# A change to a kernel

A Trainium2 kernel in raw Bass. Each change is traced through the code before it is run; then its result is given, and at the end why.

## The inputs

The reference program's inputs, by name, type and shape:

~~~text
x: float32 [16, 56, 128]
ctx_1024: float32 [16, 1500, 128]
L0_attn_Wqk_t: float32 [128, 128]
L0_attn_Wv_t: float32 [128, 128]
L0_attn_Wo_t: float32 [128, 128]
L0_attn_tau_t: float32 [16, 1, 1]
L0_attn_Wqk_c: float32 [128, 128]
L0_attn_Wv_c: float32 [128, 128]
L0_attn_Wo_c: float32 [128, 128]
L0_attn_tau_c: float32 [8, 1, 1]
L0_attn_ln1_w: float32 [128]
L0_attn_ln1_b: float32 [128]
L0_attn_ln2_w: float32 [128]
L0_attn_ln2_b: float32 [128]
L0_attn_gamma1: float32 [128]
L0_attn_gamma2: float32 [128]
L0_xattn_wq: float32 [128, 128]
L0_xattn_bq: float32 [128]
L0_xattn_wk: float32 [128, 128]
L0_xattn_bk: float32 [128]
L0_xattn_wv: float32 [128, 128]
L0_xattn_bv: float32 [128]
L0_xattn_wo: float32 [128, 128]
L0_xattn_bo: float32 [128]
L0_ffn_gate_w: float32 [8, 128]
L0_ffn_wg: float32 [8, 512, 128]
L0_ffn_wu: float32 [8, 512, 128]
L0_ffn_wd: float32 [8, 128, 512]
~~~

## The kernel

This version passes the check below. Parts that the changes do not touch are left out, as marked.

~~~python
from contextlib import ExitStack
import numpy as np
import concourse.bass as bass
from concourse import mybir
F32 = mybir.dt.float32
F32R = mybir.dt.float32r
ALU = mybir.AluOpType
ACT = mybir.ActivationFunctionType
AX = mybir.AxisListType
B, N, D, S = 16, 56, 128, 1500
H, DH = 16, 8
CH, CD = 8, 16
# ... lines 13 to 15 left out
PITCH = 64
HQ = H * N
# ... lines 18 to 25 left out
GROUPS = H // GH
SHIFT_ROW = 3 * GH * DH
BLOCK = 32
BLOCKS = D // BLOCK
OFF_BLOCK = 1e30
MATS = ["Wqk_t", "Wv_t", "Wo_t", "Wqk_c", "Wv_c", "Wo_c", "wq", "wk", "wv", "wo0", "wo1", "wo2", "wo3"]
# ... lines 32 to 44 left out
def shape_constants():
    row = np.arange(128)
    ident = np.eye(128)
    head = (row[:, None] // DH == np.arange(H)[None, :]) * 1.0
# ... lines 49 to 51 left out
    before = np.broadcast_to((np.arange(E)[None, :] < np.arange(E)[:, None]) * 1.0, (128, E, E)).reshape(128, -1)
    parts = {"ident": ident, "den": den, "block": block,
             "ones": np.ones((128, 128)), "head": head, "quarter": quarter, "before": before}
# ... lines 55 to 60 left out
def build(nc, x_in, ctx_in, mats_in, rows_in, cols_in, gate_in, consts_in, const_at, wgu_in, wd_in, out):
    ctx = ExitStack()
    with ctx:
# ... lines 64 to 67 left out
        PS = ctx.enter_context(nc.psum_tensor("PS", [128, 8, 512], F32))
        X = sb("X", [128, PAIRS, D])
        mats = sb("mats", [128, len(MATS), D])
        rows = sb("rows", [128, len(ROWS), D])
# ... lines 72 to 74 left out
        MAT = {n: mats[:, k, :] for k, n in enumerate(MATS)}
        ROW = {n: rows[:, k, :] for k, n in enumerate(ROWS)}
        COL = {n: cols[:, k:k + 1] for k, n in enumerate(COLS)}
        C = {n: consts[:, a:a + w] for n, (a, w) in const_at.items()}
# ... lines 79 to 85 left out
        T = sb("T", [128, PAIRS * 128])
        Tb = T[:, :].rearrange("p (b n) -> p b n", n=PITCH)
# ... lines 88 to 117 left out
        def power(pool, number, dst, factor, added, pairs=slice(0, PAIRS)):
# ... lines 119 to 122 left out
        def layernorm_power(pool, number, pairs=slice(0, PAIRS)):
# ... lines 124 to 141 left out
        values = sb("values", [KR, 2, KT, H // 2, 32])
# ... lines 143 to 159 left out
        def project_keys(pe, b, j, u, c, bank=MISC):
            if c == 0:
                pe.wait_ge(ctx_loaded[j], 16 * (u + 1))
            nc.tensor.matmul(bank[:, 0:KW], MAT["wk"], ctxT[:, j, KW * c:KW * c + KW], start=True, stop=True
                             ).then_inc(k_projected, 1)
        def project_values(pe, b, j, u, c, bank=MISC):
            if c == 0:
                pe.wait_ge(ctx_loaded[j], 16 * (u + 1))
            for t in range(4):
                k0 = KR * (4 * c + t)
                last = nc.tensor.matmul(bank[0:KR, 128 * t:128 * t + 128], ctxT[:, j, k0:k0 + KR], MAT["wv"],
                                        start=True, stop=True)
            last.then_inc(v_projected, 1)
        def first_keys(pe):
            for c in range(KC):
                if c > 0:
                    pe.wait_ge(k_ready, c)
                project_keys(pe, 0, 0, 0, c)
        def read_keys(act, b, j, u, c, bank=MISC):
            if later(b, 1):
                act.wait_ge(k_lo_ready, KC * (b - 1) + c + 1)
            act.wait_ge(k_projected, KC * b + c + 1)
            k = slice(KW * c, KW * c + KW)
            if c == 0 and later(b, 2):
                act.wait_ge(stack_loaded[j], 16 * STACK_DMAS * u)
                act.wait_ge(max_scored, QT7 * KC * (b - 1))
            nc.scalar.activation(k_hi[:, j, k], bank[:, 0:KW], ACT.Identity, bias=COL["bk"]).then_inc(k_hi_ready, 1)
            nc.scalar.activation(k_full[:, k], bank[:, 0:KW], ACT.Identity, bias=COL["bk"]).then_inc(k_ready, 1)
        def split_keys(pool, b, j, u):
            if later(b, 2):
                pool.wait_ge(stack_loaded[j], 16 * STACK_DMAS * u)
            for c in range(KC):
                pool.wait_ge(k_ready, KC * b + c + 1)
                k = slice(KW * c, KW * c + KW)
                nc.gpsimd.tensor_tensor(k_lo[:, j, k], k_full[:, k], k_hi[:, j, k].bitcast(F32), ALU.subtract
                                        ).then_inc(k_lo_ready, 1)
        def read_values(dve, b, j, c, bank=MISC):
            dve.wait_ge(v_projected, KC * b + c + 1)
            if c == 0 and later(b, 2):
                dve.wait_ge(pv_done, KT * (b - 1))
            nc.vector.tensor_tensor(
                values[:, j, 4 * c:4 * c + 4, :, 0:2 * DH],
                bank[0:KR, :].rearrange("p (t g d) -> p t g d", t=4, g=H // 2),
                ROW["bv"][0:KR].rearrange("p (g d) -> p g d", g=H // 2).unsqueeze(1)
                .broadcast_to([KR, 4, H // 2, 2 * DH]), ALU.add).then_inc(v_ready, 1)
        GW = GH * N
        PROBS = 3
        s1 = ExitStack()
        def sb1(name, shape, dt=F32):
            return s1.enter_context(nc.sbuf_tensor(name, shape, dt))
        with s1:
# ... lines 211 to 217 stand in the diff
            q_block = sb1("q_block", [128, 2, 2, GW])
            q_square = sb1("q_square", [128, 2, 2, GW])
            T2 = sb1("T2", [128, B, 2, PITCH])
# ... lines 221 to 227 stand in the diff
            gram_left = sb1("gram_left", [128, B, D])
            gram_right = sb1("gram_right", [128, B, D])
            gram = sb1("gram", [128, B, D])
            attn = sb1("attn", [128, B, BLOCK])
            gmin = sb1("gmin", [128, B])
            gsum = sb1("gsum", [128, B])
            z_ready = sem("z_ready")
            y_ready = sem("y_ready")
            y_turned = sem("y_turned")
            y_copied = sem("y_copied")
            coef_ready = sem("coef_ready")
            wo_ready = sem("wo_ready")
            wo_scaled_ready = sem("wo_scaled_ready")
            qk_projected = sem("qk_projected")
            qk_read = sem("qk_read")
            v1_projected = sem("v1_projected")
            v_all_ready = sem("v_all_ready")
            scaled_ready = sem("scaled_ready")
            blocks_dve = sem("blocks_dve")
            blocks_pool = sem("blocks_pool")
            logits_done = sem("logits_done")
            max_done = sem("max_done")
            shifted_ready = sem("shifted_ready")
            exp_ready = sem("exp_ready")
            sum_done = sem("sum_done")
            inverse_done = sem("inverse_done")
            probs_ready = sem("probs_ready")
            turned = sem("turned")
            turned_copied = [sem("turned_copied_0"), sem("turned_copied_1")]
            pv1_done = sem("pv1_done")
            pv1_copied = sem("pv1_copied")
            out1_done = sem("out1_done")
            out1_added = sem("out1_added")
            qkc_projected = sem("qkc_projected")
            squares_ready = sem("squares_ready")
            upper_ready = sem("upper_ready")
            left_copied = sem("left_copied")
            left_filled = sem("left_filled")
            vc_projected = sem("vc_projected")
            vc_ready = sem("vc_ready")
            gram_done = sem("gram_done")
            gram_shift = sem("gram_shift")
            gram_exp = sem("gram_exp")
            gram_ready = sem("gram_ready")
            mixed = sem("mixed")
            mixed_copied = sem("mixed_copied")
            outc_done = sem("outc_done")
            x1_ready = sem("x1_ready")
            HEADS = PS[:, 6, :]
            OUT1 = PS[:, 7, 0:D]
            def batch_block(src, p, e):
                v = src[:, :].rearrange("q (b n) -> q b n", n=PITCH)
                return v[:, bass.ds(2 * p + e, 1), 0:N].broadcast_to([128, GH, N])
            def by_head(tile):
                return tile.rearrange("p (h n) -> p h n", n=N)
            QUARTER_MASK = C["quarter"].unsqueeze(2).broadcast_to([128, GH, N])
            with nc.Block() as block:
# ... lines 285 to 295 left out
                def _(pool):
# ... lines 297 to 304 left out
                    def blocks(p, j):
                        if later(p, 2):
                            pool.wait_ge(logits_done, p - 1)
                        if later(p, 2):
                            for e in range(2):
                                nc.gpsimd.tensor_tensor(by_head(q_block[:, j, e, :]), batch_block(scaled, p, e),
                                                        QUARTER_MASK, ALU.mult)
                        for e in range(2):
                            last = nc.gpsimd.tensor_tensor(by_head(q_square[:, j, e, :]), batch_block(squared, p, e),
                                                           QUARTER_MASK, ALU.mult)
                        last.then_inc(blocks_pool, 1)
                    def scale_probs(p, j):
                        pool.wait_ge(inverse_done, p + 1)
                        tile = by_head(probs[:, p % PROBS, :])
                        nc.gpsimd.tensor_tensor(tile, tile, row_sum[:, j, :].unsqueeze(2).broadcast_to([128, H, N]), ALU.mult
                                                ).then_inc(probs_ready, 1)
                    for p in range(2):
                        blocks(p, p)
                    blocks(2, 0)
                    scale_probs(0, 0)
                    pool.wait_ge(scaled_ready, 2)
                    for p in range(PAIRS):
                        if p + 3 < PAIRS:
                            blocks(p + 3, (p + 1) % 2)
                        if p + 1 < PAIRS:
                            scale_probs(p + 1, (p + 1) % 2)
                    nc.gpsimd.memset(gram_left[:, :, :], -0.5).then_inc(left_filled, 1)
                    pool.wait_ge(left_filled, 1)
                    nc.gpsimd.memset(gram_left[PITCH // 2:PITCH, :, :], 0.0).then_inc(left_filled, 1)
                    pool.wait_ge(left_filled, 2)
                    layernorm_power(pool, 2)
                    pool.wait_ge(y_ready, 4)
                    split_keys(pool, 0, 0, 0)
                @block.scalar
                def _(act):
                    act.wait_ge(eps_added, 1)
                    nc.scalar.activation(gsum[:, 0:1], minus_half[:, 0:1], ACT.Exp)
                    act.wait_ge(consts_loaded, 48)
                    for c in range(2):
                        act.wait_ge(y_turned, c + 1)
                        nc.scalar.activation(T[:, c * 512:(c + 1) * 512], PS[:, c, :], ACT.Identity,
                                             bias=COL["ln1_b"], scale=COL["ln1_w"]).then_inc(y_copied, 1)
                    for c in range(2):
                        act.wait_ge(qk_projected, c + 1)
                        nc.scalar.copy(qkT[:, c * 512:(c + 1) * 512], PS[:, 6 + c, :]).then_inc(qk_read, 1)
                    act.wait_ge(qk_read, 2)
                    def exp(p):
                        act.wait_ge(shifted_ready, p + 1)
                        nc.scalar.activation(probs[:, p % PROBS, :], probs[:, p % PROBS, :], ACT.Exp).then_inc(exp_ready, 1)
                    for p in range(2):
# ... lines 355 to 361 stand in the diff
                        last = nc.scalar.activation(wo_quarter[:, k, :], wo_scaled[:, 0, :], ACT.Copy,
# ... lines 363 to 374 stand in the diff
                                       ).then_inc(pv1_copied, 1)
                    for p in range(PAIRS):
                        copy_turned(p, 0)
                        if p >= 1:
                            copy_heads(p - 1)
                        if p + 2 < PAIRS:
                            exp(p + 2)
                        copy_turned(p, 1)
                    copy_heads(PAIRS - 1)
                    for c in range(KC):
                        read_keys(act, 0, 0, 0, c)
                    for c in range(2):
                        act.wait_ge(y_turned, c + 3)
                        once = PS[:, c, :].rearrange("p (b n) -> p b n", n=PITCH).unsqueeze(2)
                        nc.scalar.activation(T2[:, 8 * c:8 * c + 8, :, :], once.broadcast_to([128, B // 2, 2, PITCH]),
                                             ACT.Identity, bias=COL["ln2_b"], scale=COL["ln2_w"]).then_inc(y_copied, 1)
                    for c in range(4):
                        act.wait_ge(qkc_projected, c + 1)
                        r = slice(PITCH, 2 * PITCH)
                        nc.scalar.activation(gram_right[r, 4 * c:4 * c + 4, :],
                                             PS[r, 2 + c, :].rearrange("p (b d) -> p b d", b=4), ACT.Square
                                             ).then_inc(squares_ready, 1)
                        if c == 0:
                            act.wait_ge(left_filled, 2)
                        if c >= 2:
                            act.wait_ge(upper_ready, c + 1)
                            nc.scalar.copy(gram_left[0:N, 4 * c:4 * c + 4, :],
                                           PS[0:N, 2 + c, :].rearrange("p (b d) -> p b d", b=4)).then_inc(left_copied, 1)
                    for c in range(2):
                        act.wait_ge(vc_projected, c + 1)
                        nc.scalar.copy(qkT[:, c * 512:(c + 1) * 512], PS[:, 6 + c, :]).then_inc(vc_ready, 1)
                    for c in range(2):
                        act.wait_ge(gram_shift, c + 1)
                        part = attn[:, 8 * c:8 * c + 8, :]
                        nc.scalar.activation(part, part, ACT.Exp, scale=-1.0).then_inc(gram_exp, 1)
                    for c in range(2):
                        act.wait_ge(mixed, c + 1)
                        nc.scalar.copy(gram[:, 8 * c:8 * c + 8, :],
                                       PS[:, 2 * c:2 * c + 2, :].rearrange("p a (b d) -> p (a b) d", b=4)
                                       ).then_inc(mixed_copied, 1)
                @block.vector
                def _(dve):
                    step = Steps(dve, dve_steps)
                    steps_of["dve"] = step
                    dve.wait_ge(x_loaded, 16)
                    take_moments(step, X)
                    dve.wait_ge(rstd_ready, 1)
                    normed(Y, X, rstd, y_ready)
                    dve.wait_ge(rstd_ready, 2)
                    normed(Z, X, rstd_once, z_ready)
                    dve.wait_ge(consts_loaded, 48)
                    nc.vector.tensor_scalar(bq_scaled[:, :], COL["bq"], DH ** -0.5, None, ALU.mult)
                    nc.vector.tensor_scalar(coef[:, 0:1], COL["tau_t"], 2.0 / DH ** 0.5, None, ALU.mult)
                    nc.vector.tensor_scalar(coef[:, 1:2], COL["tau_t"], -1.0 / DH ** 0.5, None, ALU.mult)
                    nc.vector.tensor_scalar(coef[:, 2:3], COL["tau_c"], -2.0 / N ** 0.5, None, ALU.mult
                                            ).then_inc(coef_ready, 1)
                    dve.wait_ge(coef_ready, 1)
                    def scale_tokens(c):
                        part = slice(c * 512, (c + 1) * 512)
                        dve.wait_ge(qk_read, c + 1)
                        nc.vector.scalar_tensor_tensor(squared[:, part], qkT[:, part], coef[:, 1:2], qkT[:, part],
                                                       ALU.mult, ALU.mult)
                        nc.vector.tensor_scalar(scaled[:, part], qkT[:, part], coef[:, 0:1], None, ALU.mult
                                                ).then_inc(scaled_ready, 1)
                    scale_tokens(0)
                    def blocks(p, j):
                        for e in range(2):
                            last = nc.vector.tensor_tensor(by_head(q_block[:, j, e, :]), batch_block(scaled, p, e),
                                                           QUARTER_MASK, ALU.mult)
                        last.then_inc(blocks_dve, 1)
                    def by_group(tile):
                        return tile.rearrange("p (g h) -> p g h", g=GROUPS)
                    def shift(p, j):
                        dve.wait_ge(logits_done, p + 1)
                        logits = PS[:, 0:GROUPS, 0:GW].rearrange("p g (h n) -> p g h n", h=GH)
                        nc.vector.tensor_reduce(out=by_group(row_max[:, j, :]), in_=logits, axis=AX.X, op=ALU.max
# ... lines 451 to 457 stand in the diff
                            ).then_inc(shifted_ready, 1)
                    def normalise(p, j):
                        dve.wait_ge(exp_ready, p + 1)
                        tile = by_head(probs[:, p % PROBS, :])
                        nc.vector.tensor_reduce(out=row_sum[:, j, :], in_=tile, axis=AX.X, op=ALU.add).then_inc(sum_done, 1)
                        dve.wait_ge(sum_done, p + 1)
                        nc.vector.reciprocal(row_sum[:, j, :], row_sum[:, j, :]).then_inc(inverse_done, 1)
                    dve.wait_ge(scaled_ready, 1)
                    for p in range(2):
                        blocks(p, p)
                    shift(0, 0)
                    scale_tokens(1)
                    shift(1, 1)
                    dve.wait_ge(weights_loaded, 32)
                    nc.vector.tensor_tensor(wo_scaled[:, 0, :], MAT["Wo_t"], ROW["gamma1"], ALU.mult
                                            ).then_inc(wo_scaled_ready, 1)
                    normalise(0, 0)
                    dve.wait_ge(z_ready, 2)
                    def add_heads(p):
                        dve.wait_ge(out1_done, p + 1)
                        nc.vector.tensor_tensor(Z[:, p, :], Z[:, p, :], OUT1, ALU.add
                                                ).then_inc(out1_added, 1)
                    for p in range(PAIRS):
                        if p + 1 < PAIRS:
                            normalise(p + 1, (p + 1) % 2)
                        if p >= 2:
                            add_heads(p - 2)
                        if p + 2 < PAIRS:
                            shift(p + 2, p % 2)
                        if p + 2 == PAIRS:
                            nc.vector.tensor_tensor(wo_scaled[:, 1, :], MAT["Wo_c"], ROW["gamma2"], ALU.mult
                                                    ).then_inc(wo_scaled_ready, 1)
                    for p in range(PAIRS - 2, PAIRS):
                        add_heads(p)
                    dve.wait_ge(out1_added, PAIRS)
                    layernorm(dve, step, 2, Z, Y, y_ready)
                    step.mark(nc.vector.tensor_tensor(X[:, :, :], X[:, :, :], Z[:, :, :], ALU.add))
                    dve.wait_ge(left_filled, 2)
                    def copy_gram(side, r, c):
                        return nc.vector.tensor_copy(side[0:r, 4 * c:4 * c + 4, :],
                                                     PS[0:r, 2 + c, :].rearrange("p (b d) -> p b d", b=4))
                    for c in range(4):
                        dve.wait_ge(qkc_projected, c + 1)
                        last = copy_gram(gram_right, PITCH, c)
                        if c < 2:
                            last = copy_gram(gram_left, N, c)
                        last.then_inc(upper_ready, 1)
                    half_of = [128, B // 2, BLOCK]
                    mask = C["block"].unsqueeze(1).broadcast_to(half_of)
                    for c in range(2):
                        part, least = attn[:, 8 * c:8 * c + 8, :], gmin[:, 8 * c:8 * c + 8]
                        dve.wait_ge(gram_done, c + 1)
                        step.mark(nc.vector.scalar_tensor_tensor(
                            part, PS[:, c, 0:8 * BLOCK].rearrange("p (b d) -> p b d", d=BLOCK), coef[:, 2:3], mask,
                            ALU.mult, ALU.add))
                        step.wait()
                        step.mark(nc.vector.tensor_reduce(out=least, in_=part, axis=AX.X, op=ALU.min))
                        step.wait()
                        nc.vector.tensor_tensor(part, part, least.unsqueeze(2).broadcast_to(half_of), ALU.subtract
                                                ).then_inc(gram_shift, 1)
                    for c in range(2):
                        part, total = attn[:, 8 * c:8 * c + 8, :], gsum[:, 8 * c:8 * c + 8]
                        dve.wait_ge(gram_exp, c + 1)
                        step.mark(nc.vector.tensor_reduce(out=total, in_=part, axis=AX.X, op=ALU.add))
                        step.wait()
                        step.mark(nc.vector.reciprocal(total, total))
                        step.wait()
                        nc.vector.tensor_tensor(part, part, total.unsqueeze(2).broadcast_to(half_of), ALU.mult
                                                ).then_inc(gram_ready, 1)
                    dve.wait_ge(cleared, 1)
                    for c in range(2):
                        read_values(dve, 0, 0, c, (SPARE, MISC)[c])
                    for c in range(2):
                        dve.wait_ge(outc_done, c + 1)
                        nc.vector.tensor_tensor(X[:, 4 * c:4 * c + 4, :], X[:, 4 * c:4 * c + 4, :],
                                                PS[:, 4 + c, :].rearrange("p (b d) -> p b d", b=4), ALU.add
                                                ).then_inc(x1_ready, 1)
                    read_values(dve, 0, 0, 2, SPARE)
                    dve.wait_ge(x1_ready, 2)
                @block.tensor
                def _(pe):
                    def turn_tokens(number):
                        for c in range(2):
                            pe.wait_ge(y_ready, 2 * number + c + 1)
                            for p in range(4):
                                last = nc.tensor.transpose(PS[:, c, 128 * p:128 * p + 128], Y[:, 4 * c + p, :], C["ident"])
                            last.then_inc(y_turned, 1)
                    pe.wait_ge(consts_loaded, 48)
                    turn_tokens(0)
                    pe.wait_ge(weights_loaded, 32)
                    for c in range(2):
                        pe.wait_ge(y_copied, c + 1)
# ... lines 550 to 557 stand in the diff
                        if not later(p, 2):
                            pe.wait_ge(blocks_dve, p + 1)
                        pe.wait_ge(blocks_pool, p + 1)
                        if later(p, 1):
                            pe.wait_ge(shifted_ready, p)
                        for g in range(GROUPS):
                            r = slice(32 * g, 32 * g + 32)
                            for e in range(2):
                                rows_ = slice(PITCH * e, PITCH * e + PITCH)
                                tokens = slice(128 * p + PITCH * e, 128 * p + PITCH * e + PITCH)
                                nc.tensor.matmul(PS[rows_, g, 0:GW], qkT[r, tokens],
                                                 q_block[r, j, e, :], start=True, stop=False)
                    def logit_squares(p, j):
                        for g in range(GROUPS):
                            r = slice(32 * g, 32 * g + 32)
                            for e in range(2):
                                last = nc.tensor.matmul(PS[PITCH * e:PITCH * e + PITCH, g, 0:GW],
# ... lines 575 to 600 stand in the diff
                        if p == 0:
                            pe.wait_ge(wo_ready, 1)
                        else:
                            pe.wait_ge(out1_added, p)
                        for k in range(4):
                            for e in range(2):
                                last = nc.tensor.matmul(PS[PITCH * e:PITCH * e + PITCH, 7, 0:D],
                                                        heads_out[:, p % 2, e, PITCH * k:PITCH * k + PITCH],
                                                        wo_quarter[:, k, :], start=(k == 0), stop=(k == 3))
                        last.then_inc(out1_done, 1)
                    for p in range(2):
                        logit_products(p, p)
                        logit_squares(p, p)
                        if p == 1:
                            pe.wait_ge(qk_read, 2)
                        for b in range(8 * p, 8 * p + 8):
                            project_tokens(b)
                    pe.wait_ge(v_all_ready, 4)
                    for p in range(PAIRS):
                        if p + 2 < PAIRS:
                            logit_products(p + 2, p % 2)
                            logit_squares(p + 2, p % 2)
                        turn_probs(p, 0)
                        if p >= 1:
                            attend(p - 1)
                        turn_probs(p, 1)
                        if p >= 1:
                            project_heads(p - 1)
                    attend(PAIRS - 1)
                    project_heads(PAIRS - 1)
                    pe.wait_ge(out1_added, PAIRS)
                    first_keys(pe)
                    turn_tokens(1)
                    pe.wait_ge(y_copied, 4)
                    for b in range(B):
                        twice = T2[:, b, :, :].rearrange("p a n -> p (a n)")
                        mm = nc.tensor.matmul(PS[:, 2 + b // 4, 128 * (b % 4):128 * (b % 4) + 128], twice, MAT["Wqk_c"],
                                              start=True, stop=True)
                        if b % 4 == 3:
                            mm.then_inc(qkc_projected, 1)
                    pe.wait_ge(k_ready, KC)
                    for c in range(2):
                        nc.tensor.matmul(PS[:, 6 + c, :], MAT["Wv_c"], T2[:, 8 * c:8 * c + 8, 0, :], start=True, stop=True
                                         ).then_inc(vc_projected, 1)
                    for b in range(B):
                        if b % 4 == 0:
                            pe.wait_ge(squares_ready, b // 4 + 1)
                            pe.wait_ge(upper_ready, b // 4 + 1)
                            if b >= 8:
                                pe.wait_ge(left_copied, b // 4 - 1)
                        r = slice(0, PITCH + N)
                        for q in range(BLOCKS):
                            own = slice(BLOCK * q, BLOCK * q + BLOCK)
                            mm = nc.tensor.matmul(PS[own, b // 8, BLOCK * (b % 8):BLOCK * (b % 8) + BLOCK],
                                                  gram_left[r, b, own], gram_right[r, b, own], start=True, stop=True)
                        if b % 8 == 7:
                            mm.then_inc(gram_done, 1)
# ... lines 658 to 661 left out
                    for c in range(2):
                        pe.wait_ge(gram_ready, c + 1)
                        for g in range(8 * c, 8 * c + 8):
                            for q in range(BLOCKS):
                                own = slice(BLOCK * q, BLOCK * q + BLOCK)
# ... lines 667 to 671 left out
                    for c in range(2):
                        for p in range(4 * c, 4 * c + 4):
                            for e in range(2):
                                last = nc.tensor.matmul(
                                    PS[PITCH * e:PITCH * e + PITCH, 4 + c, 128 * (p % 4):128 * (p % 4) + 128],
                                    qkT[:, 128 * p + PITCH * e:128 * p + PITCH * e + PITCH], gram[:, 2 * p + e, :],
# ... lines 678 to 682 left out
        w_down = sb("w_down", [128, 2, IT, D])
# ... lines 684 to 694 left out
        with s2:
# ... lines 696 to 701 left out
            HALF_TILES = [slice(0, -(-HALF // 128)), slice(-(-HALF // 128), QT7)]
# ... lines 703 to 735 left out
            q_all = sb2("q_all", [128, B * PITCH])
            Y2 = q_all[:, :].rearrange("p (a d) -> p a d", a=PAIRS)
            q_hi = sb2("q_hi", [128, B * PITCH], F32R)
# ... lines 739 to 780 left out
            REST = [slice(2 * PITCH, 8 * PITCH), slice(8 * PITCH, B * PITCH)]
            OSUM = PS[:, 6, 0:4 * N]
            DEN = PS[:, 6, 4 * N:8 * N]
            OUT2 = bank("out", 0)[:, 0:D]
            with nc.Block() as block:
                @block.sync
                def _(sp):
# ... lines 788 to 796 left out
                    def load_copies(batches, loaded):
                        for q, part in enumerate((q_hi[:, :].bitcast(F32), q_hi[:, :].bitcast(F32), q_all[:, :])):
                            for g in range(GROUPS):
                                sp.dma_start(q_copies[32 * q:32 * q + 32, g, batches, :].bitcast(F32),
                                             part[32 * g:32 * g + 32].rearrange("p (b n) -> p b n", n=PITCH)
# ... lines 802 to 809 left out
                    load_copies(slice(0, 2), first_copies_loaded)
                    sp.wait_ge(ones_ready, 1)
                    sp.dma_start(k_stack[SHIFT_ROW:SHIFT_ROW + 1, :, :, :].rearrange("p j g k -> p (j g) k").bitcast(F32),
                                 ones_row.unsqueeze(1).broadcast_to([1, 2 * GROUPS, S])).then_inc(ones_loaded, 16)
# ... lines 814 to 818 left out
                    load_copies(slice(2, B), copies_loaded)
# ... lines 820 to 833 left out
                def _(pool):
                    layernorm_power(pool, 3, slice(0, 1))
# ... lines 836 to 838 left out
                    layernorm_power(pool, 4, slice(1, PAIRS))
# ... lines 840 to 845 left out
                    def blocks(b, j):
                        q = q_hi[:, :].bitcast(F32).rearrange("p (b n) -> p b n", n=PITCH)[:, bass.ds(b, 1), 0:N]
                        nc.gpsimd.tensor_tensor(q_block_hi[:, j, :].rearrange("p (h n) -> p h n", h=H),
                                                q.broadcast_to([128, H, N]),
                                                C["head"].unsqueeze(2).broadcast_to([128, H, N]), ALU.mult
                                                ).then_inc(q_blocks, 1)
                    def stack_queries(b, j):
                        lay = [SHIFT_ROW, GROUPS, GH, N]
                        own = C["quarter"][0:SHIFT_ROW, :].unsqueeze(1).unsqueeze(3).broadcast_to(lay)
                        nc.gpsimd.tensor_tensor(
                            q_stack[0:SHIFT_ROW, j, :].rearrange("p (g h n) -> p g h n", g=GROUPS, h=GH),
                            q_copies[:, :, bass.ds(b, 1), :].bitcast(F32).broadcast_to(lay), own, ALU.mult
# ... lines 858 to 862 left out
                    rest = slice(2 * PITCH, B * PITCH)
# ... lines 864 to 867 left out
                    nc.gpsimd.tensor_tensor(X[:, :, :], X[:, :, :], ROW["bo"].unsqueeze(1).broadcast_to([128, PAIRS, D]),
# ... lines 869 to 882 left out
                def _(act):
                    def copy_y2(c, dst, src):
                        act.wait_ge(y2_turned, c + 1)
                        nc.scalar.copy(dst, src).then_inc(y2_copied, 1)
                    read_keys(act, 1, 1, 0, 0, FIRST_KEY_BANKS[0])
                    copy_y2(0, T[:, 0:2 * PITCH], PS[:, 1, 0:2 * PITCH])
# ... lines 889 to 898 left out
                    for c, part in enumerate(REST):
# ... lines 900 to 903 left out
                        nc.scalar.copy(q_hi[:, part], q_all[:, part]).then_inc(q_rounded, 1)
                    def negate_rows(b, j, u, a):
# ... lines 906 to 908 left out
                        r = slice(0, HALF_TILES[a].stop - HALF_TILES[a].start)
# ... lines 910 to 916 left out
                    def copy_sums(b):
                        act.wait_ge(pv_done, KT * (b + 1))
                        act.wait_ge(o_scaled, b + 1)
                        nc.scalar.copy(heads_sum[:, :], OSUM).then_inc(o_copied, 1)
# ... lines 921 to 935 left out
                def _(dve):
# ... lines 937 to 947 left out
                    first = slice(0, 2 * PITCH)
# ... lines 949 to 954 left out
                    for a in range(2):
                        heads = slice(H // 2 * a, H // 2 * a + H // 2)
                        lay = [128, H // 2, N]
                        nc.vector.tensor_tensor(q_block_hi[:, 0, HALF * a:HALF * a + HALF].rearrange("p (h n) -> p h n", n=N),
                                                q_hi[:, 0:N].bitcast(F32).unsqueeze(1).broadcast_to(lay),
                                                C["head"][:, heads].unsqueeze(2).broadcast_to(lay), ALU.mult
# ... lines 961 to 981 left out
                    def invert(b, a):
                        half = slice(2 * N * a, 2 * N * a + 2 * N)
# ... lines 984 to 989 left out
                    def residual(b, j, u):
                        dve.wait_ge(out_done, b + 1)
                        r = slice(PITCH * j, PITCH * j + N)
                        nc.vector.tensor_tensor(X[r, bass.ds(u, 1), :], X[r, bass.ds(u, 1), :],
                                                OUT2[r, :].unsqueeze(1), ALU.add).then_inc(x2_ready, 1)
# ... lines 995 to 1021 left out
                def _(pe):
# ... lines 1023 to 1028 left out
                    nc.tensor.transpose(PS[:, 1, 0:2 * PITCH], Y2[:, 0, :], C["ident"]).then_inc(y2_turned, 1)
                    pe.wait_ge(y2_copied, 1)
                    nc.tensor.matmul(PS[:, 0, 0:2 * PITCH], MAT["wq"], T[:, 0:2 * PITCH], start=True, stop=True
# ... lines 1032 to 1034 left out
                    def turn_rest():
                        pe.wait_ge(k_ready, 2 * KC)
                        for c, pairs in enumerate((range(1, 4), range(4, PAIRS))):
                            pe.wait_ge(y2_rest, c + 1)
                            for p in pairs:
                                last = nc.tensor.transpose(PS[:, 6 + c, 128 * (p % 4):128 * (p % 4) + 128], Y2[:, p, :],
                                                           C["ident"])
                            last.then_inc(y2_turned, 1)
                    def project_rest():
                        for c, part in enumerate(REST):
                            pe.wait_ge(y2_copied, c + 2)
                            nc.tensor.matmul(PS[:, 0:2, :].rearrange("p a n -> p (a n)")[:, part], MAT["wq"], T[:, part],
# ... lines 1047 to 1070 left out
                    def turn_max(b, a):
# ... lines 1072 to 1076 left out
                        nc.tensor.transpose(turn_bank(b, a)[:, 0:128], max_turn[:, a, :], C["ident"]).then_inc(max_turned, 1)
# ... lines 1078 to 1107 left out
                    def denominators(b):
                        pe.wait_ge(o_copied, b + 1)
                        nc.tensor.matmul(DEN, C["den"], heads_sum[:, :], start=True, stop=True
                                         ).then_inc(den_done, 1)
                    def project_out(b, j):
                        pe.wait_ge(o_scaled, b + 2)
                        take_bank(BANK_OF["out", 0], (x2_ready, b + 1))
                        for n in range(4):
                            last = nc.tensor.matmul(OUT2[PITCH * j:PITCH * j + N, :], heads_out2[:, N * n:N * n + N],
                                                    MAT[f"wo{n}"], start=(n == 0), stop=(n == 3))
# ... lines 1118 to 1180 left out
        with s3:
            UNITS = 2 * IT
            Y3 = sb3("Y3", [128, PAIRS, D])
            w_hi = sb3("w_hi", [128, 2, 2 * I], F32R)
            w_lo = sb3("w_lo", [128, 2, 2 * I], F32R)
            X3 = sb3("X3", [128, TT, D])
# ... lines 1187 to 1234 left out
            with nc.Block() as block:
                @block.sync
                def _(sp):
                    sp.wait_ge(y3_ready, 2)
                    for b, n, tile, row, size in moves:
                        r0 = PITCH * (b % 2) + n
# ... lines 1241 to 1267 left out
                def _(act):
                    def round_weights(e, j, u):
# ... lines 1270 to 1272 left out
                        nc.scalar.copy(w_hi[:, j, :], w_gate_up[:, j, :]).then_inc(w_rounded, 1)
                    act.wait_ge(x2_ready, B)
                    round_weights(0, 0, 0)
                    for c in range(2):
                        act.wait_ge(y3_turned, c + 1)
                        rows_, part = slice(c * HALF, (c + 1) * HALF), PS[:, c, :].rearrange("p (b n) -> p b n", n=PITCH)
                        for dst in (T_hi, T3):
                            last = nc.scalar.copy(dst[:, rows_].rearrange("p (b n) -> p b n", n=N), part[:, :, 0:N])
# ... lines 1281 to 1295 left out
                def _(dve):
# ... lines 1297 to 1300 left out
                    for c in range(2):
                        part = slice(c * HALF, (c + 1) * HALF)
                        nc.vector.tensor_tensor(T_lo[:, part], T3[:, part], T_hi[:, part].bitcast(F32), ALU.subtract
                                                ).then_inc(*((summed, FREE_BANKS) if c == 0 else (t_split, 1)))
                    def route(k):
                        all_pairs = [128, TT, E, E]
                        if k == 0:
# ... lines 1308 to 1312 left out
                            other = logit[:, :, :].unsqueeze(2).broadcast_to(all_pairs)
                            own = logit[:, :, :].unsqueeze(3).broadcast_to(all_pairs)
                            nc.vector.tensor_tensor(beats[:, :, :, :], other, own, ALU.is_gt)
                            step.mark(nc.vector.tensor_tensor(ties[:, :, :, :], other, own, ALU.is_equal))
                        if k == 1:
                            step.wait()
                            nc.vector.tensor_tensor(weight[:, :, :], logit[:, :, :],
                                                    best[:, :].unsqueeze(2).broadcast_to([128, TT, E]), ALU.subtract
                                                    ).then_inc(route_shifted, 1)
                            before = C["before"].rearrange("p (e f) -> p e f", e=E).unsqueeze(1).broadcast_to(all_pairs)
# ... lines 1323 to 1339 left out
                        if k == 7:
                            step.wait()
                            step.mark(nc.vector.tensor_tensor(weight[:, :, :], weight[:, :, :],
                                                              weight_sum[:, :].unsqueeze(2).broadcast_to([128, TT, E]), ALU.mult))
# ... lines 1344 to 1374 left out
                def _(pe):
                    for c in range(2):
                        pe.wait_ge(y3_ready, c + 1)
                        for p in range(4):
                            last = nc.tensor.transpose(PS[:, c, 128 * p:128 * p + 128], Y3[:, 4 * c + p, :], C["ident"])
# ... lines 1380 to 1401 left out
                    def period(e, j, u):
                        down_turn[0] = u if j == 1 else u - 1
                        pe.wait_ge(w_split, e + 1)
                        for k in range(UNITS):
# ... lines 1406 to 1408 left out
                            for side, done in ((0, gate_done), (1, up_done)):
                                w = slice(I * side + 128 * t, I * side + 128 * t + 128)
                                bank = PS[:, 2 * side + k % 2, 0:HALF]
# ... lines 1412 to 1421 left out
def lay_out(a):
    a = {k: np.asarray(v) for k, v in a.items()}
    f = np.float32
    x = np.zeros((128, PAIRS, D), f)
    for e in range(2):
        x[PITCH * e:PITCH * e + N] = a["x"][e::2].transpose(1, 0, 2)
    wo_t = a["L0_xattn_wo"].T.reshape(2, 4, 2, DH, D)
    wo = np.zeros((2, 2, 4, 32, D), f)
# ... lines 1430 to 1432 left out
    wo = wo.reshape(4, 128, D)
# ... lines 1434 to 1436 left out
    rows = np.ascontiguousarray(np.broadcast_to(rows, (128, 4, D)))
    cols = np.stack([a["L0_attn_ln1_w"], a["L0_attn_ln1_b"], a["L0_attn_ln2_w"], a["L0_attn_ln2_b"],
                     a["L0_xattn_bq"], a["L0_xattn_bk"],
                     np.repeat(a["L0_attn_tau_t"].reshape(H), DH), np.repeat(a["L0_attn_tau_c"].reshape(CH), CD)], axis=1)
    wgu = np.concatenate([a["L0_ffn_wg"].transpose(0, 2, 1), a["L0_ffn_wu"].transpose(0, 2, 1)], axis=2)
    wd = a["L0_ffn_wd"].reshape(E, D, IT, 128).transpose(0, 3, 2, 1)
# ... lines 1443 to 1445 left out
def program(nc, arrays):
    args = {k: nc.dram_tensor(k, v.shape, mybir.dt.from_np(v.dtype), kind="ExternalInput").ap() for k, v in arrays.items()}
    out = nc.dram_tensor("out", (128, TT, D), F32, kind="ExternalOutput").ap()
    build(nc, const_at=shape_constants()[1], out=out, **args)
def kernel(**inputs):
# ... lines 1451 to 1455 left out
    got = run_bass_kernel_spmd(nc, [arrays], core_ids=[0]).results[0]["out"]
    return np.ascontiguousarray(got.transpose(1, 0, 2)).reshape(B, N, D)
~~~

## The check

Each version is built for the chip and then run in the instruction-level simulator with its race detector on. The run must end, and the outputs must be finite and agree with the reference within bounds. A version can fail by a data race, a semaphore race, a deadlock, NaN or inf, wrong values, a read of memory that it has not written, or a refusal by the build. The simulator fills memory that was never written with NaN and refuses most reads of bytes that still belong to an earlier tile.

## Change 1, to the kernel above

~~~diff
--- before.py
+++ after.py
@@ -211,7 +211,7 @@
             Z = sb1("Z", [128, PAIRS, D])
             Y = sb1("Y", [128, PAIRS, D])
             qkT = sb1("qkT", [128, PAIRS * 128])
-            v_all = sb1("v_all", [N, B, D])
+            v_all = sb1("v_all", [128, B, D])
             coef = sb1("coef", [128, 3])
             scaled = sb1("scaled", [128, PAIRS * 128])
             squared = sb1("squared", [128, PAIRS * 128])
@@ -221,7 +221,7 @@
             row_max = sb1("row_max", [128, 2, H])
             row_sum = sb1("row_sum", [128, 2, H])
             probs = sb1("probs", [128, PROBS, HQ])
-            probsT = sb1("probsT", [N, 2, H, 128])
+            probsT = sb1("probsT", [PITCH + N, 2, 2, 4, 128])
             heads_out = sb1("heads_out", [128, 2, 2, 4 * PITCH])
             wo_quarter = sb1("wo_quarter", [128, 4, D])
             wo_scaled = sb1("wo_scaled", [128, 2, D])
@@ -355,7 +355,7 @@
                         for c in range(2 * p, 2 * p + 2):
                             act.wait_ge(v1_projected, c + 1)
                             nc.scalar.copy(v_all[:, 4 * c:4 * c + 4, :],
-                                           PS[0:N, 4 + c, :].rearrange("p (b d) -> p b d", b=4)).then_inc(v_all_ready, 1)
+                                           PS[:, 4 + c, :].rearrange("p (b d) -> p b d", b=4)).then_inc(v_all_ready, 1)
                         exp(p)
                     act.wait_ge(wo_scaled_ready, 1)
                     for k in range(4):
@@ -363,12 +363,9 @@
                                                     scale=C["quarter"][:, k:k + 1])
                     last.then_inc(wo_ready, 1)
                     def copy_turned(p, a):
-                        for c in range(2):
-                            act.wait_ge(turned, 4 * p + 2 * a + c + 1)
-                            h0 = 8 * a + 4 * c
-                            last = nc.scalar.copy(probsT[:, p % 2, h0:h0 + 4, :],
-                                                  PS[0:N, 4 + c, :].rearrange("p (h n) -> p h n", h=4))
-                        last.then_inc(turned_copied[a], 1)
+                        act.wait_ge(turned, 2 * p + a + 1)
+                        nc.scalar.copy(probsT[:, p % 2, a, :, :], PS[0:PITCH + N, 4 + a, :].rearrange("p (h n) -> p h n", h=4)
+                                       ).then_inc(turned_copied[a], 1)
                     def copy_heads(p):
                         act.wait_ge(pv1_done, p + 1)
                         nc.scalar.copy(heads_out[:, p % 2, :, :], HEADS.rearrange("p (e n) -> p e n", e=2)
@@ -451,7 +448,7 @@
                                                 ).then_inc(max_done, 1)
                         dve.wait_ge(max_done, p + 1)
                         if p >= PROBS:
-                            dve.wait_ge(turned, 4 * (p - PROBS + 1))
+                            dve.wait_ge(turned, 2 * (p - PROBS + 1))
                         nc.vector.tensor_tensor(
                             probs[:, p % PROBS, :].rearrange("p (g h n) -> p g h n", g=GROUPS, h=GH), logits,
                             by_group(row_max[:, j, :]).unsqueeze(3).broadcast_to([128, GROUPS, GH, N]), ALU.subtract
@@ -550,8 +547,10 @@
                         nc.tensor.matmul(PS[:, 6 + c, :], MAT["Wqk_t"], T[:, c * 512:(c + 1) * 512], start=True, stop=True
                                          ).then_inc(qk_projected, 1)
                     def project_tokens(b):
-                        mm = nc.tensor.matmul(PS[0:N, 4 + b // 4, 128 * (b % 4):128 * (b % 4) + 128], Tb[:, b, 0:N],
-                                              MAT["Wv_t"], start=True, stop=True)
+                        for side in range(2):
+                            mm = nc.tensor.matmul(PS[PITCH * side:PITCH * side + PITCH, 4 + b // 4,
+                                                     128 * (b % 4):128 * (b % 4) + 128], Tb[:, b, :], MAT["Wv_t"],
+                                                  start=True, stop=True)
                         if b % 4 == 3:
                             mm.then_inc(v1_projected, 1)
                     def logit_products(p, j):
@@ -575,26 +574,28 @@
                                                         C["ones"][r, 0:PITCH], q_square[r, j, e, :], start=False, stop=True)
                         last.then_inc(logits_done, 1)
                     def turn_probs(p, a):
-                        if a == 1:
-                            pe.wait_ge(turned_copied[0], p + 1)
-                        else:
+                        if a == 0:
                             pe.wait_ge(probs_ready, p + 1)
-                            if p >= 1:
-                                pe.wait_ge(turned_copied[1], p)
-                        for h in range(8):
-                            last = nc.tensor.transpose(PS[0:N, 4 + h // 4, 128 * (h % 4):128 * (h % 4) + 128],
-                                                       probs[:, p % PROBS, (8 * a + h) * N:(8 * a + h + 1) * N], C["ident"])
-                            if h % 4 == 3:
-                                last.then_inc(turned, 1)
+                        if p >= 1:
+                            pe.wait_ge(turned_copied[a], p)
+                        for h in range(4):
+                            for side in range(2):
+                                head = 8 * a + 4 * side + h
+                                last = nc.tensor.matmul(
+                                    PS[PITCH * side:PITCH * side + N, 4 + a, 128 * h:128 * h + 128],
+                                    probs[:, p % PROBS, head * N:(head + 1) * N], C["ident"], start=True, stop=True)
+                        last.then_inc(turned, 1)
                     def attend(p):
-                        pe.wait_ge(turned_copied[1], p + 1)
+                        for a in range(2):
+                            pe.wait_ge(turned_copied[a], p + 1)
                         if p >= 1:
                             pe.wait_ge(pv1_copied, p)
                         for e in range(2):
                             for k in range(4):
+                                r = slice(PITCH * (k % 2), PITCH * (k % 2) + N)
                                 last = nc.tensor.matmul(
-                                    PS[32 * k:32 * k + 32, 6, 256 * e:256 * e + 256], v_all[:, 2 * p + e, 32 * k:32 * k + 32],
-                                    probsT[:, p % 2, 4 * k:4 * k + 4, PITCH * e:PITCH * e + PITCH], start=True, stop=True)
+                                    PS[32 * k:32 * k + 32, 6, 256 * e:256 * e + 256], v_all[r, 2 * p + e, 32 * k:32 * k + 32],
+                                    probsT[r, p % 2, k // 2, :, PITCH * e:PITCH * e + PITCH], start=True, stop=True)
                         last.then_inc(pv1_done, 1)
                     def project_heads(p):
                         pe.wait_ge(pv1_copied, p + 1)
~~~

### Trace

1. The diff, hunk by hunk.
 - `v_all` goes from 56 to 128 partitions.
 - `probsT` goes from `[N, 2, H, 128]` to `[PITCH + N, 2, 2, 4, 128]`.
 - The ACT copy into `v_all` takes all 128 rows of banks 4..7.
 - `copy_turned(p, a)` becomes one copy of `PS[0:120, 4 + a, :]`, waiting on `turned` at 2p+a+1.
 - DVE `shift` waits on `turned` at `2 * (p - PROBS + 1)`.
 - `project_tokens` writes each batch twice, to rows 0..63 and 64..127.
 - `turn_probs` uses matmuls against `C["ident"]`, half `a` only in bank 4+a, with two sides in the partitions and one increment.
 - `attend` waits on both `turned_copied` semaphores and takes rows 0..55 or 64..119 by `k % 2`.

2. Space and shapes. `probsT` had 2·16·128 = 4096 elements per partition and now has 2·2·4·128 = 4096. `v_all` keeps 16·128. Only partition counts rise, so no bytes are added along a partition.

3. `project_tokens(b)`. The stationary operand `Tb[:, b, :]` is [128, 64], the moving one `Wv_t` is [128, 128], and the output is 64 rows by 128 columns. For b = 0 the two writes go to bank 4, columns 0..127, rows 0..63 and 64..127. For b = 7 they go to bank 5, columns 384..511, and for b = 15 to bank 7. Are columns 56..63 of a batch in `T` written? ACT writes `T[:, c * 512:(c + 1) * 512]` whole, from transposes of whole 128-row tiles of `Y`. `lay_out` starts `x` with zeros, so the padded tokens are defined at the source. PE already used these columns, since `logit_products` takes 64 tokens of `qkT`. `mm.then_inc(v1_projected, 1)` sits on side 1, the later matmul. The Trainium skill's TensorE page says matmuls start and end in program order, so side 0 is finished too. For b ≥ 8 banks 6 and 7 are freed by `pe.wait_ge(qk_read, 2)`. Closed.

4. The `v_all` copy. It reads 128 rows of bank 4+c after `v1_projected` reaches c+1, and all 128 rows and 512 columns were written by the four batches of that c. Rows 64..127 of `v_all` are therefore a second copy of the batch, with token n at row 64+n.

5. `turn_probs`. For p = 0, a = 0, side 1, h = 2 the head is 6. The operand `probs[:, 0, 336:392]` is [128, 56], the identity is [128, 128], and the output is rows 64..119, bank 4, columns 256..383. The product is probs.T, the value the transpose gave. M = 56 at partition 64 stays in the upper half of the array; `OUT2[PITCH * j:PITCH * j + N, :]` has the same geometry. K is 128, so all rows of `probs` matter, since an undefined row would spread through the sum. `logit_products` writes both 64-row halves of the logits and `shift` writes 128 rows, so none is missing. Each matmul is a group of its own with `start=True, stop=True`, so the cleared bits on bank × quadrants harm no open sum.

6. Does `copy_turned` read rows that nobody wrote? `PS[0:PITCH + N, 4 + a, :]` includes rows 56..63, which the turn leaves alone. Those rows of banks 4 and 5 hold the padded tokens of `project_tokens`, columns 0..511, written for b = 0..7. Before the change they would have been unwritten; the 64-wide stationary operand covers them. The skill's PSUM page says that `first_mm` clears bits and not data, so the read finds finite numbers. Rows 56..63 of `probsT` are then never read, because `attend` uses 0..55 and 64..119.

7. Semaphore counts. `turned` rises once per (p, a), only from PE, in order.
 - p = 0: values 1 and 2; ACT waits for 2·0+0+1 = 1 and then 2.
 - p = 3: values 7 and 8; ACT waits for 7 and 8.
 - p = 7: values 15 and 16, likewise.
 - `shift(3)` overwrites slot 0, used by pair 0, which is done at 2; the wait is 2·(3−3+1) = 2. `shift(7)` overwrites slot 1 of pair 4, done at 10; the wait is 2·5 = 10.
 
 Each agrees.

8. PSUM reuse. `turn_probs(1, 0)` overwrites bank 4 after `turned_copied[0]` ≥ 1, and `turn_probs(1, 1)` bank 5 after `turned_copied[1]` ≥ 1. At p = 0 neither wait is present; does V projection data still get read? `pe.wait_ge(v_all_ready, 4)` precedes the loop, so ACT has read banks 4..7. The old wait for half 0 before half 1 is gone, but the halves now have separate banks, so ACT reading bank 4 while PE writes bank 5 is no collision. The `probs_ready` wait stays with a = 0, ahead on the same queue.

9. `probsT` reuse. `copy_turned(2, 0)` overwrites slot 0, read by `attend(0)`. ACT passed `copy_heads(0)` in its trip 1, which waits for `pv1_done` ≥ 1. For p = 7, `copy_heads(5)` in trip 6 waited for 6. `attend(p)` waits for both halves at p+1, so its reads follow both copies.

10. Head mapping in `attend`. k = 0 takes side 0 of a = 0, heads 0..3; k = 1 takes side 1 of a = 0, heads 4..7; k = 2 and 3 give 8..11 and 12..15. This equals 8a + 4·side + h. The moving operand is [56, 4, 64], 256 columns; both operands start at the same partition, 0 or 64, and the output starts at 32k. These are legal tile positions.

11. Can the two row tiles of `attend` collide in bank 6? k = 0 uses rows 0..63 of the array and k = 1 uses 64..127, and they may overlap in time. The skill's PSUM page quotes AWS that different row tiles cannot access the same bank at once, while it measures the error for two such writes into one bank × 32-partition quadrant. Here k fixes the quadrant, and quadrant k is always written from row tile 64·(k % 2), for e = 0 and 1 alike. So no quadrant is written from two row tiles within a pair. Later `attend` calls keep the mapping, and bank 6 is released by `pv1_copied` ≥ p. By quadrant this is disjoint; a detector judging whole banks would object, which leaves some risk.

12. Deadlock. PE trip p needs `turned_copied[a]` ≥ p, from ACT trip p−1. That ACT trip needs `pv1_done` ≥ p−1, from `attend(p-2)` in PE trip p−1, and `exp(p+1)`. `exp(p+1)` needs `shift(p+1)`, which needs logits of PE trip p−1 and `turned` ≥ 2(p−1), from PE trip p−2. Each need points backward. In PE trip p−1, `attend(p-2)` stands between the two turns and waits for ACT copies of pair p−2 only. No cycle.

13. Weighing. Counts, reuse, mapping and written rows all close. The riskiest new access is the read of rows 56..63 in `copy_turned`, closed by `Tb[:, b, :]` writing 64 rows. Beside it stands the shared bank 6 in `attend`, closed by the `32 * k` output quadrant. The forecast is that the version passes.

Verdict before the run: it passes the check (chance of passing: 86 in 100).

### Result

The version passed the check. It also gave the right result on a Trainium2 chip.

## Why change 1 passed

A near version was refused by the build:

~~~text
AssertionError: matmul: the stationary operand (lhsT) lowers to [[1024, 128], [0, 2], [1, 64]], which must be a [K, M] pattern with exactly one free dimension (got 3 dims including the partition dim); slice or rearrange lhsT so its free dims merge (the compiler back end: "RHS AP can only have one free dimension")
  line 1449, in program: build(nc, const_at=shape_constants()[1], out=out, **args)
  line 534, in build: @block.tensor
  line 617, in _: project_tokens(b)
  line 551, in project_tokens: mm = nc.tensor.matmul(PS[:, 4 + b // 4, 128 * (b % 4):128 * (b % 4) + 128], twice, MAT["Wv_t"],
~~~

From that version to this one:

~~~diff
--- before.py
+++ after.py
@@ -548,7 +548,8 @@
                                          ).then_inc(qk_projected, 1)
                     def project_tokens(b):
-                        twice = Tb[:, b, :].unsqueeze(1).broadcast_to([128, 2, PITCH])
-                        mm = nc.tensor.matmul(PS[:, 4 + b // 4, 128 * (b % 4):128 * (b % 4) + 128], twice, MAT["Wv_t"],
-                                              start=True, stop=True)
+                        for side in range(2):
+                            mm = nc.tensor.matmul(PS[PITCH * side:PITCH * side + PITCH, 4 + b // 4,
+                                                     128 * (b % 4):128 * (b % 4) + 128], Tb[:, b, :], MAT["Wv_t"],
+                                                  start=True, stop=True)
                         if b % 4 == 3:
                             mm.then_inc(v1_projected, 1)
@@ -581,7 +582,7 @@
                             for side in range(2):
                                 head = 8 * a + 4 * side + h
-                                last = nc.tensor.transpose(
+                                last = nc.tensor.matmul(
                                     PS[PITCH * side:PITCH * side + N, 4 + a, 128 * h:128 * h + 128],
-                                    probs[:, p % PROBS, head * N:(head + 1) * N], C["ident"])
+                                    probs[:, p % PROBS, head * N:(head + 1) * N], C["ident"], start=True, stop=True)
                         last.then_inc(turned, 1)
                     def attend(p):
~~~

The place that could most easily have broken is the doubling of the V projection. `attend` now reads `v_all[r, ...]` from rows 0..55 or 64..119, so each batch must reach both halves of the partitions.

The near version did this in one matmul whose stationary operand was `Tb[:, b, :].unsqueeze(1).broadcast_to([128, 2, PITCH])`. A step of 0 with count 2 cannot merge with 64 elements of step 1. The message prints it as `[[1024, 128], [0, 2], [1, 64]]` and states the deciding rule: lhsT must have exactly one free dimension.

The line that keeps this version right is `for side in range(2)`. Its stationary operand is the plain slice `Tb[:, b, :]`, 128 by 64 with one free dimension, and the output slice supplies the second half. Increments stay at one per four batches, because `if b % 4 == 3` stands after that loop. They cover both sides, because `mm` is then the side-1 matmul, and the Trainium skill's TensorE page has matmuls complete in program order.

The new operands `probs[:, p % PROBS, head * N:(head + 1) * N]` and `v_all[r, 2 * p + e, 32 * k:32 * k + 32]` also have one free dimension each.

The near version's `nc.tensor.transpose` in `turn_probs` also became a matmul. The build stopped earlier, so its effect there is not run.

The trace in hindsight. Step 2 is false in one product: 2·2·4·128 is 2048, not 4096, so `probsT` takes half its former space along a partition; the conclusion that no bytes are added still holds. Step 12's word "only" leaves out that `attend` also waits on `pv1_copied`, the heads copy of the pair before; that need points backward too, so the absence of a cycle stands. Steps 3 and 5 decided it: they trace both sides of the projection and of the turn. Step 3 gives `Tb[:, b, :]` as [128, 64] but names no limit on the stationary operand's free dimensions, so the rule behind the near version's refusal went untested.

The semaphore counts hold: `turned` ends at 16, `shift(3)` waits for 2 and `shift(7)` for 10.

Step 11's doubt, that "a detector judging whole banks would object", is settled: the check accepted bank 6, and the chip gave the right result. The run also settles step 6's read of rows 56..63.

Step 3's finite padded tokens rest partly on the normalisation lines left out.

To carry over. When a change repeats a matmul's stationary operand to fill more output partitions, write out its lowered pattern and check that the free dimensions merge into one; a broadcast of step 0 beside several elements of step 1 does not, while two matmuls with plain slices do.
